# A change to a kernel

A Trainium2 kernel in raw Bass. Each change is traced through the code before it is run; then its result is given, and at the end why.

## The inputs

The reference program's inputs, by name, type and shape:

~~~text
L0_attn_x: float32 [2, 1024, 128]
L0_attn_Wq: float32 [128, 128]
L0_attn_Wk: float32 [128, 128]
L0_attn_Wv: float32 [128, 128]
L0_attn_Wbeta: float32 [128, 32]
L0_attn_bbeta: float32 [32]
L0_attn_Wo: float32 [128, 128]
L0_attn_bo: float32 [128]
L0_attn_ln_gamma: float32 [128]
L0_attn_ln_beta: float32 [128]
L0_ffn_router_w: float32 [8, 128]
L0_ffn_w1: float32 [8, 128, 512]
L0_ffn_w2: float32 [8, 512, 128]
L0_c: float32 [2, 128]
L0_wmod: float32 [128, 768]
~~~

## The kernel

This version passes the check below. Parts that the changes do not touch are left out, as marked.

~~~python
import numpy as np
import concourse.bass as bass
from concourse import mybir
from contextlib import ExitStack
F32 = mybir.dt.float32
BF16 = mybir.dt.bfloat16
U32 = mybir.dt.uint32
ALU = mybir.AluOpType
ACT = mybir.ActivationFunctionType
AX = mybir.AxisListType
P = 128
B, S, DM = 2, 1024, 128
H, DH, C = 16, 8, 2
HC = H * C
ROPE_HALF = DH // 2
NE, FF = 8, 512
TOPK = 2
NTOK = B * S
PAIRS = NTOK * TOPK
# ... lines 20 to 23 left out
TG = 4
GPB = S // (TG * P)
GROUPS = B * GPB
BLK = 32
BPT = P // BLK
# ... lines 29 to 38 left out
GT = TG * P
RW = DM + 2
CM = CAP - 1
CT = CM // P
ARENA = 24064
ROWS = 12 * 512
FA = (CT + 1) // 2
CH = 1 + FA * P
NHALF = [(0, CH), (CH, CAP - CH)]
# ... lines 48 to 57 stand in the diff
    _at += _w
NCONST = _at
WALL = 3 * DM + HC
ROWV = 3 * DM + HC
def constants():
    c = np.zeros((P, NCONST), np.float32)
    p = np.arange(P)
    r, t = p[:, None], p[None, :]
    same = r // BLK == t // BLK
    c[:, COL["ident"]] = np.eye(P)
# ... lines 68 to 79 left out
    c[:, COL["smask"]] = (p // (C * DH))[:, None] == (np.arange(SW) // E1)[None, :]
    c[:, COL["tri"]] = r < t
    c[:, COL["spread"]] = r % (HALF * C) == t // DH
    col = np.arange(TG * 2 * BPT)[None, :] // BPT
    c[:, COL["tile_half"]] = (p // (HALF * C))[:, None] == col
    c[:, COL["blk"]] = (p // BLK)[:, None] == np.arange(BPT)[None, :]
    inv = (1.0 / 10000.0 ** (np.arange(0, DH, 2, dtype=np.float32) / np.float32(DH))).astype(np.float32)
    ang = (np.arange(S, dtype=np.float32)[:, None] * inv[None, :]).astype(np.float32)
    tab = lambda f: np.tile(f(ang).astype(np.float32).reshape(S // P, P, ROPE_HALF).transpose(1, 0, 2).reshape(P, -1), (1, B))
    c[:, COL["cos"]] = tab(np.cos)
# ... lines 90 to 96 stand in the diff
VECTOR_OUT = [g for g in OUT_ORDER if g not in POOL_OUT]
class Event:
    def __init__(self, sem, per, ahead):
        self.sem, self.per, self.ahead = sem, per, per if ahead else 0
    def now(self, step, k=None):
        return step * self.per + (self.ahead + (self.per if k is None else k))
    def before(self, step, k=None):
        assert self.ahead
        return step * self.per + (self.per if k is None else k)
class Part:
    def __init__(self, g, step, lo, hi, banks):
        self.g, self.step, self.lo, self.hi = g, step, lo, hi
        self.n = hi - lo
        self.tiles = range(lo, hi)
        self.T_y, self.T_o, self.T_n, self.T_l, self.T_h = banks
        self.stats = 2 * (2 * lo + 1) if lo else 0
def program(nc, x_d, wall_d, wo_d, rows_d, rwt_d, w1_d, w2_d, ct_d, wmod_d, const_d, bo_d, out_d):
# ... lines 114 to 121 stand in the diff
        return w2_d[bass.ds(e, 1), :, :].rearrange("e (f p) h -> p (e f) h", p=P)
    ctx = ExitStack()
    with ctx:
        def sb(name, shape, dt=F32):
            return ctx.enter_context(nc.sbuf_tensor(name, shape, dt))
        def sem(name):
            return ctx.enter_context(nc.semaphore(name))
        ahead_of = {"dve": [], "act": [], "pe": [], "pool": [], "sp": []}
        def event(name, per, ahead=None):
            e = Event(sem(name), per, ahead)
            if ahead:
                ahead_of[ahead].append(e)
            return e
        const = sb("const", [P, NCONST])
        K = {n: const[:, s] for n, s in COL.items()}
# ... lines 137 to 158 left out
        gate_b = sb("gate_b", [P, B, GPB, DM])
# ... lines 160 to 164 left out
        def carver():
            at = [0]
            def carve(*shape):
                n = int(np.prod(shape))
                v = arena[:, at[0]:at[0] + n]
                at[0] += n
                assert at[0] <= ARENA
                names = "abcd"[:len(shape)]
                return v.rearrange(f"p ({' '.join(names)}) -> p {' '.join(names)}", **dict(zip(names, shape)))
            return carve
        carve = carver()
        X = sb("X", [P, GROUPS, TG * DM])
# ... lines 177 to 226 left out
        row = sb("row", [P, TG, TOPK, RW])
        lg = sb("lg", [P, TG, NE])
        mx = sb("mx", [P, TG, NE])
        ix = sb("ix", [P, TG, NE], U32)
        ef = sb("ef", [P, TG, TOPK])
        oh = sb("oh", [P, TG, TOPK, NE])
        msk = sb("msk", [P, TG, NE], BF16)
        pre = sb("pre", [P, TG + 1, NE], BF16)
        rm = sb("rm", [P, TG, TOPK, NE])
        rk = sb("rk", [P, TG, TOPK])
        ov = sb("ov", [P, TG, TOPK])
# ... lines 238 to 243 stand in the diff
        w0 = sb("w0", [P, TG])
        carve = carver()
        w1t = sb("w1t", [P, 2, FF])
        w2t = sb("w2t", [P, 2, FT, DM])
        xb = carve(2, CT, RW)
        lastx = sb("lastx", [NE, RW])
        last_p = sb("last_p", [P, 2, DM])
# ... lines 251 to 257 stand in the diff
        orow = carve(2, CT, DM)
# ... lines 259 to 264 stand in the diff
        T4 = ps[:, 4, :]
        T5 = ps[:, 5, :]
        T6 = ps[:, 6, :]
# ... lines 268 to 277 left out
        s_filled = sem("dram_filled")
# ... lines 279 to 284 left out
        s_trib = sem("tri_done")
# ... lines 286 to 352 left out
        lg_done = event("logits_done", 1)
        mx_done = event("top_done", TG)
        ix_done = event("top_index", TG)
# ... lines 356 to 368 stand in the diff
        w2_in = [event(f"w2_in{u}", 16) for u in range(2)]
        xb_in = [event(f"xb_in{u}", 16) for u in range(2)]
        s_lastx, s_lastT, s_lastT_sb = sem("last_in"), sem("last_T"), sem("last_T_sb")
        bT_ps = [event(f"slots_T_ps{u}", 1) for u in range(2)]
        bT_done = [event(f"slots_T{u}", 3, "dve") for u in range(2)]
        meta_done = [event(f"slot_meta{u}", 1) for u in range(2)]
        up_ps = [event(f"up_ps{u}", 2 * FT, "pe") for u in range(2)]
        hid_done = [event(f"hidden{u}", 2 * FT, "act") for u in range(2)]
        r_ps = [event(f"rows_ps{u}", CT, "pe") for u in range(2)]
        last_done = [event(f"last_products{u}", FT, "dve") for u in range(2)]
        r_done = [event(f"rows_done{u}", CT + 1, "dve") for u in range(2)]
        osc = [event(f"rows_out{u}", 16 * CT) for u in range(2)]
# ... lines 381 to 388 stand in the diff
        def whole(g):
            return Part(g, g, 0, TG, (T6, T7, T4, T4, T5))
        half_a = Part(GROUPS - 1, GROUPS - 1, 0, TG // 2, (T4, T5, T4, T4, T5))
        half_b = Part(GROUPS - 1, GROUPS, TG // 2, TG, (T6, T7, T6, T6, T7))
        def rope_table(name, g):
            v = K[name].rearrange("p (g t d) -> p g t d", g=GROUPS, t=TG)[:, bass.ds(g, 1), :, :]
# ... lines 395 to 402 stand in the diff
        def apart(eng):
            eng.sem_inc(s_apart, 1)
        def start_ahead(eng, who):
# ... lines 406 to 408 left out
        def _(sp):
            sp.dma_start(X[:, 0].rearrange("p (t c) -> p t c", c=DM), x_v[0]).then_inc(s_x0, 16)
# ... lines 411 to 418 left out
            sp.dma_start(X[:, 1:].rearrange("p g (t c) -> p (g t) c", c=DM),
# ... lines 420 to 422 left out
                sp.dma_start(w1t[:, u, :], w1_v(u)).then_inc(w1_in[u].sem, 16)
                sp.dma_start(w2t[:, u], w2_v(u)).then_inc(w2_in[u].sem, 16)
            sp.wait_ge(s_fillms, 3)
# ... lines 426 to 432 stand in the diff
                sp.sem_inc(rows_left.sem, 1)
            sp.wait_ge(scat.sem, scat.now(GROUPS - 1))
            def slots(e):
                return disp_d[bass.ds(e * CAP, CM), :].rearrange("(p a) c -> p (a c)", a=CT)
            sp.dma_start(xb[:, 0, :, :].rearrange("p a c -> p (a c)"), slots(0)).then_inc(xb_in[0].sem, 16)
            sp.dma_start(lastx[:], disp_d[0:NE * CAP, :].rearrange("(e s) c -> e s c", s=CAP)[:, CM, :]).then_inc(s_lastx, 16)
            sp.dma_start(xb[:, 1, :, :].rearrange("p a c -> p (a c)"), slots(1)).then_inc(xb_in[1].sem, 16)
            def next_slots(u, i):
                sp.wait_ge(bT_ps[u].sem, bT_ps[u].now(i))
                sp.wait_ge(meta_done[u].sem, meta_done[u].now(i))
                sp.dma_start(xb[:, u, :, :].rearrange("p a c -> p (a c)"), slots(i * 2 + (u + 2))).then_inc(xb_in[u].sem, 16)
            def outs_gone(u, i):
                sp.wait_ge(osc[u].sem, osc[u].now(i))
                sp.sem_inc(outs_left[u].sem, 1)
            for i in range(NE // 2 - 1):
# ... lines 448 to 451 left out
                sp.wait_ge(r_ps[0].sem, r_ps[0].now(i))
                sp.dma_start(w2t[:, 0], w2_v(i * 2 + 2)).then_inc(w2_in[0].sem, 16)
                outs_gone(0, i)
                sp.wait_ge(up_ps[1].sem, up_ps[1].now(i))
                sp.dma_start(w1t[:, 1, :], w1_v(i * 2 + 3)).then_inc(w1_in[1].sem, 16)
# ... lines 457 to 467 stand in the diff
                else:
                    sp.wait_ge(s_yo, VECTOR_OUT.index(g) + 1)
                sp.dma_start(out_v[g], yo[:, g]).then_inc(s_out, 16)
            sp.wait_ge(s_out, 16 * GROUPS)
        @block.gpsimd
        def _(pool):
            g_ = nc.gpsimd
            g_.memset(half_neg[:], -0.5).then_inc(s_ms, 1)
            g_.memset(one_neg[:], -1.0).then_inc(s_ms, 1)
            g_.memset(ones_row[:], 1.0).then_inc(s_ms, 1)
            g_.memset(ones_col[:], 1.0).then_inc(s_ms, 1)
            g_.memset(ones_b[:], 1.0).then_inc(s_ms, 1)
            start_ahead(pool, "pool")
            pool.wait_ge(s_ms, 5)
            def inv_std(p, n):
                pool.wait_ge(stats_b.sem, stats_b.now(p.g, p.stats + (n + 1) * (2 * p.n + 1)))
                g_.tensor_tensor(rstd[:, 0, p.lo:p.hi], ve[:, 0, p.lo:p.hi], half_neg[:, 0, p.lo:p.hi], ALU.pow).then_inc(rstd_done.sem, 1)
            def gated_rows(p):
# ... lines 486 to 492 stand in the diff
                pool.wait_ge(prow_done.sem, prow_done.now(p.step))
                apart(pool)
                for t in p.tiles:
                    for k in range(TOPK):
                        pool.indirect_dma_start(disp_d, bass.IndirectOffsetOnAxis(ap=idx[:, t, k:k + 1], axis=0),
                                                row[:, t, k, :], None, bounds_check=ROWS - 1, oob_is_err=False).then_inc(scat.sem, 16)
            def group_table(v, g, tiles=TG):
                return v[:].rearrange("p b g c -> p (b g) c")[:, bass.ds(g, 1), :].to_broadcast([P, tiles, DM])
            def rows_of(v, g):
                return v[:, bass.ds(g, 1), :].rearrange("p g (t c) -> p (g t) c", c=DM)
            def rope_products(g):
                pool.wait_ge(raw_done.sem, raw_done.now(g))
                uv = raw[:, :, 0:2 * DM].rearrange("p t (h r d) -> p t h r d", r=2, d=ROPE_HALF)
                g_.tensor_tensor(m3[:], uv[:, :, :, 0, :], rope_table("sin", g), ALU.mult).then_inc(rope_b.sem, 1)
                g_.tensor_tensor(m4[:], uv[:, :, :, 1, :], rope_table("cos", g), ALU.mult).then_inc(rope_b.sem, 1)
            def residual_bias(g):
# ... lines 509 to 511 left out
                g_.tensor_tensor(x_, x_, group_table(attn_b, g), ALU.add).then_inc(xb_done.sem, 1)
            def query_factors(g):
                pool.wait_ge(ex_done.sem, ex_done.now(g))
                g_.tensor_tensor(fq[:], ex[:, 0:TG * HC].unsqueeze(2).to_broadcast([P, TG * HC, NSUB]),
                                 K["qmask"].unsqueeze(1).to_broadcast([P, TG * HC, NSUB]), ALU.mult).then_inc(fq_done.sem, 1)
            def keys_decayed(g):
                pool.wait_ge(phi_done.sem, phi_done.now(g))
                for t in range(TG):
                    f = ex[:, (2 * TG + t) * HC:(2 * TG + t + 1) * HC].rearrange("p (h c) -> p h c", c=C)
                    g_.tensor_tensor(ks[:, t], phi[:, t, H:2 * H, :].unsqueeze(2).to_broadcast([P, H, C, DH]),
                                     f.unsqueeze(3).to_broadcast([P, H, C, DH]), ALU.mult).then_inc(ks_done.sem, 1)
            def mask_states(g, t):
# ... lines 524 to 526 left out
                else:
                    pool.wait_ge(att_ps.sem, att_ps.before(g, TG - 1 + t))
                pairs = [P, BPT * 2, SW // PW, PW]
                g_.tensor_tensor(sbd[:, t % 2].rearrange("p j a (h w) -> p (j a) h w", w=PW),
                                 state[:, BPT * t:BPT * (t + 1)].rearrange("p j a w -> p (j a) w").unsqueeze(2).to_broadcast(pairs),
                                 K["smask"].rearrange("p (h w) -> p h w", w=PW).unsqueeze(1).to_broadcast(pairs), ALU.mult).then_inc(sbd_done.sem, 1)
# ... lines 533 to 559 left out
            for n, at in enumerate((slice(1, 2), slice(2, GROUPS + 1))):
                pool.wait_ge(stats_a.sem, stats_a.now(0 if n == 0 else GROUPS - 1))
                g_.tensor_tensor(rstd[:, at], ve[:, at], half_neg[:, at], ALU.pow).then_inc(s_rstd, 1)
# ... lines 563 to 568 left out
            residual_bias(0)
            for g in range(GROUPS - 1):
                pool_body(g, True)
# ... lines 572 to 597 stand in the diff
            act.preload_act_table_set("natural_log_exp_and_others")
            start_ahead(act, "act")
            act.wait_ge(s_cs, 1)
            a_.activation(c_e[:], c_s[:], ACT.Exp, scale=-1.0).then_inc(s_ce, 1)
            def rows_of(v, g):
                return v[:, bass.ds(g, 1), :].rearrange("p g (t c) -> p (g t) c", c=DM)
            def normalised(g):
                act.wait_ge(s_shift, 2 if g else 1)
                at = bass.ds(g + 1, 1)
                for t in range(TG):
                    a_.activation(n1[:, t, :], rows_of(X, g)[:, t, :], ACT.Identity, bias=shift[:, at, t],
                                  scale=rstd[:, at, t]).then_inc(n1_done.sem, 1)
            def layer_input(g):
                act.wait_ge(n1T.sem, n1T.now(g))
                act.wait_ge(s_modc_sb, 3)
                a_.activation(hT[:], T4, ACT.Identity, bias=modc[:, 0, bass.ds(g, 1)], scale=modc[:, 1, bass.ds(g, 1)]).then_inc(hT_done.sem, 1)
# ... lines 614 to 622 left out
            def factors(g):
# ... lines 624 to 628 left out
                a_.activation(ex[:], T4[:, 0:3 * TG * HC], ACT.Exp, scale=-1.0).then_inc(ex_done.sem, 1)
                if g:
                    act.wait_ge(st_done.sem, st_done.now(g - 1))
                a_.activation(dec[:], T4[:, 3 * TG * HC:3 * TG * HC + TG * 2 * BPT], ACT.Exp, scale=-1.0).then_inc(dec_done.sem, 1)
# ... lines 633 to 641 left out
            def keys_T(g):
                act.wait_ge(tk.sem, tk.now(g))
                a_.copy(kT[:], T4).then_inc(kT_done.sem, 1)
            def values(g):
# ... lines 646 to 649 left out
                for j in range(BPT):
                    a_.mul(vx[:, :, j, :], v1[:].rearrange("p t h e -> p t (h e)"), K["blk"][:, j:j + 1]).then_inc(vx_done.sem, 1)
# ... lines 652 to 665 left out
            def second_input(p):
                act.wait_ge(n2T.sem, n2T.now(p.step))
                at = bass.ds(p.g, 1)
# ... lines 669 to 745 left out
        def _(dve):
# ... lines 747 to 782 left out
                v_.tensor_tensor(m1[:], uv[:, :, :, 0, :], rope_table("cos", g), ALU.mult).then_inc(rope_a.sem, 1)
                v_.tensor_tensor(m2[:], uv[:, :, :, 1, :], rope_table("sin", g), ALU.mult).then_inc(rope_a.sem, 1)
# ... lines 785 to 816 left out
            def states(g, t, first=False):
                dve.wait_ge(u_ps.sem, u_ps.now(g, t + 1))
                for j in range(BPT):
                    n = BPT * t + j
                    for a in range(2):
# ... lines 822 to 831 left out
                        at = (2 * t + a) * BPT + j
# ... lines 833 to 850 left out
            def own_norm(p):
# ... lines 852 to 854 left out
                for t in p.tiles:
                    v_.scalar_tensor_tensor(z3[:, t, :], p.T_o[:, t * P:(t + 1) * P], mv[:, 0, t, 0:1], ag, ALU.subtract, ALU.mult).then_inc(z3_done.sem, 1)
                dve.wait_ge(rstd_done.sem, rstd_done.now(p.step, 1))
                dve.wait_ge(xb_done.sem, xb_done.now(p.g))
                for t in p.tiles:
                    dve.wait_ge(z3_done.sem, z3_done.now(p.g, t + 1))
                    v_.scalar_tensor_tensor(x2[:, t, :], z3[:, t, :], rstd[:, 0, t:t + 1], rows_of(X, p.g)[:, t, :], ALU.mult, ALU.add).then_inc(x2_done.sem, 1)
            def second_statistics(p):
                layernorm(x2, 0, stats_b.sem, stats_b.now(p.g, p.stats + 2 * p.n + 1), p.lo, p.hi,
                          ready=lambda t: (x2_done.sem, x2_done.now(p.g, t + 1)))
            def second_norm(p):
                dve.wait_ge(rstd_done.sem, rstd_done.now(p.step, 2))
                for t in p.tiles:
                    v_.tensor_scalar(n2[:, t, :], x2[:, t, :], mv[:, 0, t, 0:1], rstd[:, 0, t:t + 1], ALU.subtract, ALU.mult).then_inc(n2_done.sem, 1)
            def choice(p):
                at = slice(p.lo, p.hi)
                dve.wait_ge(lg_ps.sem, lg_ps.now(p.step))
                v_.tensor_copy(lg[:, at], p.T_l[:, 0:TG * NE].rearrange("p (t e) -> p t e", e=NE)[:, at]).then_inc(lg_done.sem, 1)
                dve.wait_ge(lg_done.sem, lg_done.now(p.step))
# ... lines 874 to 880 left out
                v_.tensor_tensor(dl[:, at], mx[:, at, 1], mx[:, at, 0], ALU.subtract).then_inc(dl_done.sem, 1)
                dve.wait_ge(ix_done.sem, ix_done.now(p.g, p.hi))
                v_.tensor_copy(ef[:, at], ix[:, at, 0:TOPK]).then_inc(choice_steps.sem, 1)
                if p.lo == 0:
                    v_.tensor_copy(pre[:, 0, :], pre[:, TG, :]).then_inc(pre_done.sem, 1)
                dve.wait_ge(choice_steps.sem, choice_steps.now(p.step, 1))
                v_.tensor_tensor(oh[:, at], K["iota"].unsqueeze(1).unsqueeze(1).to_broadcast([P, p.n, TOPK, NE]),
                                 ef[:, at].unsqueeze(3).to_broadcast([P, p.n, TOPK, NE]), ALU.is_equal).then_inc(choice_steps.sem, 1)
                dve.wait_ge(choice_steps.sem, choice_steps.now(p.step, 2))
                v_.tensor_tensor(msk[:, at], oh[:, at, 0, :], oh[:, at, 1, :], ALU.add).then_inc(choice_steps.sem, 1)
                dve.wait_ge(choice_steps.sem, choice_steps.now(p.step, 3))
                for t in p.tiles:
                    dve.wait_ge(pre_done.sem, pre_done.now(p.g, t + 1))
                    v_.tensor_tensor(pre[:, t + 1, :], pre[:, t, :], msk[:, t, :], ALU.add).then_inc(pre_done.sem, 1)
            def slot(p):
                at = slice(p.lo, p.hi)
                dve.wait_ge(rk_ps.sem, rk_ps.now(p.step))
# ... lines 898 to 900 left out
                f.then_inc(slot_steps.sem, 1)
                dve.wait_ge(slot_steps.sem, slot_steps.now(p.step, 1))
                v_.tensor_reduce(rk[:, at], rm[:, at], AX.X, ALU.add).then_inc(slot_steps.sem, 1)
                dve.wait_ge(slot_steps.sem, slot_steps.now(p.step, 2))
                v_.tensor_scalar(ov[:, at], rk[:, at], float(CAP), 1e6, ALU.is_ge, ALU.mult).then_inc(slot_steps.sem, 1)
                v_.scalar_tensor_tensor(sl[:, at], ef[:, at], float(CAP), rk[:, at], ALU.mult, ALU.add).then_inc(slot_steps.sem, 1)
                dve.wait_ge(slot_steps.sem, slot_steps.now(p.step, 4))
                dve.wait_ge(rows_left.sem, rows_left.before(p.g))
                v_.tensor_tensor(idx[:, at], sl[:, at], ov[:, at], ALU.add).then_inc(idx_done.sem, 1)
            def weights(p):
                at = slice(p.lo, p.hi)
                dve.wait_ge(de_done.sem, de_done.now(p.step))
                v_.tensor_scalar(dp[:, at], de[:, at], 1.0, None, ALU.add).then_inc(slot_steps.sem, 1)
                dve.wait_ge(slot_steps.sem, slot_steps.now(p.step, 5))
                v_.reciprocal(w0[:, at], dp[:, at]).then_inc(slot_steps.sem, 1)
# ... lines 916 to 922 stand in the diff
                v_.tensor_tensor(x_, x2[:, p.lo:p.hi, :], gh[:, p.lo:p.hi, :], ALU.add).then_inc(base_done.sem, 1)
            def dve_body(g, more):
                n = g + 1
# ... lines 926 to 937 left out
                if more:
                    dve.wait_ge(st_done.sem, st_done.now(g))
                    v_.tensor_scalar(state[:, 0], state[:, 0], K["keep"][:, bass.ds(n, 1)], None, ALU.mult).then_inc(carry_done.sem, 1)
# ... lines 941 to 951 left out
                    states(n, 1)
                    second_norm(whole(g))
                    choice(whole(g))
# ... lines 955 to 961 stand in the diff
                    own_norm(half_a)
                    normed(g, 2)
                    second_statistics(half_a)
# ... lines 965 to 982 left out
            v_.tensor_scalar(c_s[:], c_e[:], 1.0, None, ALU.add).then_inc(s_cs, 1)
# ... lines 984 to 986 left out
            v_.tensor_tensor(c_silu[:], cT[:], c_e[:], ALU.mult).then_inc(s_csilu, 1)
            dve.wait_ge(s_csilu, 1)
            v_.tensor_copy(c_rep[:], c_silu[:].unsqueeze(2).to_broadcast([P, B, P])).then_inc(s_crep, 1)
# ... lines 990 to 999 left out
            v_.tensor_scalar(modc[:, 1:4:2, :], modc[:, 1:4:2, :], 1.0, None, ALU.add).then_inc(s_modc_sb, 1)
            for g in range(1, GROUPS):
                statistics(g)
            clipped_logits(0)
            shifts(2, 2, GROUPS + 1)
            dve.wait_ge(s_const, 16)
            v_.tensor_copy(tri_b[:], K["tri"]).then_inc(s_trib, 1)
# ... lines 1007 to 1013 stand in the diff
            dve.wait_ge(s_modb, 1)
            for b in range(B):
# ... lines 1016 to 1026 left out
            v_.tensor_scalar(gsign[:], gv, 0.0, 2.0, ALU.is_ge, ALU.mult).then_inc(s_gate, 1)
            v_.tensor_scalar(gates[:], gv, -1.0, 0.25, ALU.mult, ALU.max).then_inc(s_gate, 1)
# ... lines 1029 to 1031 left out
            for n in range(2):
                v_.scalar_tensor_tensor(gates[:, :, n, :], gsign[:, :, n, :], -1.0, gabs[:, :, n, :], ALU.add, ALU.mult).then_inc(s_gate, 1)
# ... lines 1034 to 1037 left out
            for out_, j in ((attn_g, 1), (attn_b, 2)):
                v_.tensor_tensor(out_[:], per_group(gates[:, :, 0, :]),
                                 vecs[:, j * DM:(j + 1) * DM].unsqueeze(1).unsqueeze(1).to_broadcast([P, B, GPB, DM]), ALU.mult).then_inc(s_tables, 1)
            v_.tensor_copy(gate_b[:], per_group(gates[:, :, 1, :])).then_inc(s_tables, 1)
# ... lines 1042 to 1044 left out
            def last_slots():
                v_.memset(lastT[:, NE:NE + 1], 0.0).then_inc(s_lastT_sb, 1)
                dve.wait_ge(s_lastT, 1)
                v_.tensor_copy(lastT[:, 0:NE], T6[:, 0:NE]).then_inc(s_lastT_sb, 1)
                dve.wait_ge(s_lastT_sb, 2)
            def slots_T(u, i, e):
                dve.wait_ge(bT_ps[u].sem, bT_ps[u].now(i))
                dve.wait_ge(up_ps[u].sem, up_ps[u].before(i))
                v_.tensor_copy(bT[:, u, 1:513], T4).then_inc(bT_done[u].sem, 1)
                v_.tensor_copy(bT[:, u, 513:CAP], T5[:, 0:P]).then_inc(bT_done[u].sem, 1)
                if isinstance(e, int) and e == 0:
                    last_slots()
                v_.tensor_copy(bT[:, u, 0:1], lastT[:, e:e + 1] if isinstance(e, int) else lastT[:, bass.ds(e, 1)]).then_inc(bT_done[u].sem, 1)
            def slot_meta(u, i):
# ... lines 1059 to 1064 stand in the diff
                for a in range(lo, hi):
                    dve.wait_ge(r_ps[u].sem, r_ps[u].now(i, a + 1))
                    v_.tensor_scalar(orow[:, u, a, :], row_bank(u, a)[:, 0:P], meta[:, u, a, 1:2], None, ALU.mult).then_inc(r_done[u].sem, 1)
            def last_products(u, i):
                dve.wait_ge(w2_in[u].sem, w2_in[u].now(i))
                dve.wait_ge(hid_done[u].sem, hid_done[u].now(i, FT))
                v_.tensor_scalar(last_p[:, u], w2t[:, u, 0, :], hid[:, u, 0, 0:1], None, ALU.mult).then_inc(last_done[u].sem, 1)
                for f in range(1, FT):
                    dve.wait_ge(last_done[u].sem, last_done[u].now(i, f))
                    v_.scalar_tensor_tensor(last_p[:, u], w2t[:, u, f, :], hid[:, u, f, 0:1], last_p[:, u], ALU.mult, ALU.add).then_inc(last_done[u].sem, 1)
# ... lines 1075 to 1110 stand in the diff
            start_ahead(pe, "pe")
            pe.wait_ge(s_vec, 16)
            pe.wait_ge(s_ms, 5)
# ... lines 1114 to 1116 left out
            for n, j in enumerate((0, 1, 3, 4)):
                f = mm(ps[:, 0, n * B:(n + 1) * B], wmod[:, j * DM:(j + 1) * DM], c_silu[:], start=True, stop=True)
# ... lines 1119 to 1121 left out
            def tr(out, in_, **kw):
                return nc.tensor.transpose(out, in_, ident[0:in_.shape[0], 0:in_.shape[0]])
# ... lines 1124 to 1142 left out
            def exponents(g):
# ... lines 1144 to 1146 left out
                mm(T4[:, 448:448 + BPT], rv, K["blk"], start=True, stop=True).then_inc(sum_ps.sem, 1)
# ... lines 1148 to 1214 left out
            def scores(g, t):
                pe.wait_ge(w_done.sem, w_done.now(g, t) if t else w_done.before(g))
                apart(pe)
                def head_groups(w, j, st, mv_, **kw):
                    at = w * P
# ... lines 1220 to 1236 left out
            def output_T(p):
                pe.wait_ge(y_done.sem, y_done.now(p.g, p.hi))
# ... lines 1239 to 1248 left out
            def out_project(p):
                pe.wait_ge(yT_done.sem, yT_done.now(p.step))
# ... lines 1251 to 1259 left out
            def route(p):
                pe.wait_ge(h2T_done.sem, h2T_done.now(p.step))
# ... lines 1262 to 1264 left out
                for t in p.tiles:
                    f = tr(p.T_h[:, t * P:(t + 1) * P], h2T[:, t * P:(t + 1) * P])
                f.then_inc(h2_ps.sem, 1)
            def ranks(p):
                pe.wait_ge(lg_done.sem, lg_done.now(p.step))
                pe.wait_ge(pre_done.sem, pre_done.now(p.g, p.hi + 1))
                rk_o = p.T_l[:, 64 + p.lo * NE:64 + p.hi * NE]
                mm(rk_o, tri_b[:], msk[:, p.lo:p.hi].rearrange("p t e -> p (t e)"), start=True, stop=False)
                mm(rk_o, ones_b[:], pre[:, p.lo:p.hi, :].rearrange("p t e -> p (t e)"), start=False, stop=True).then_inc(rk_ps.sem, 1)
            def pe_body(g, more):
# ... lines 1275 to 1281 stand in the diff
                    project(n)
                attention(g, 1)
                tile_ahead(g, 3)
# ... lines 1285 to 1304 left out
                else:
                    pe.wait_ge(slot_steps.sem, slot_steps.before(g))
                    pe.wait_ge(row_done.sem, row_done.before(g))
# ... lines 1308 to 1325 left out
            pe.wait_ge(s_crep, 1)
            for b in range(B):
                mm(ps[:, 2 + 4 * b, :], c_rep[:, b, :], wmod[:, 0:512], start=True, stop=True)
# ... lines 1329 to 1335 stand in the diff
            decayed_query_T(0)
            pe.wait_ge(s_gate, 2)
            adds(0, 0, first=True)
# ... lines 1339 to 1341 left out
            for g in range(GROUPS - 1):
                pe_body(g, True)
            pe_body(GROUPS - 1, False)
            def slots_T(u, i):
# ... lines 1346 to 1348 left out
                else:
                    pe.wait_ge(bT_done[1].sem, bT_done[1].before(i))
# ... lines 1351 to 1353 left out
            def up(u, i, lo, hi):
                if lo == 0:
                    pe.wait_ge(w1_in[u].sem, w1_in[u].now(i))
                    pe.wait_ge(bT_done[u].sem, bT_done[u].now(i))
                for k in range(lo, hi):
                    f, n = UPS[k]
                    c0, cn = NHALF[n]
                    if k >= 4:
                        pe.wait_ge(hid_done[u].sem, hid_done[u].now(i, k - 3))
                    elif u:
                        pe.wait_ge(hid_done[0].sem, hid_done[0].now(i, 5 + k))
                    else:
                        pe.wait_ge(hid_done[1].sem, hid_done[1].before(i, 5 + k))
                    mm(ps[:, k % 4, 0:cn], w1t[:, u, f * P:(f + 1) * P], bT[:, u, c0:c0 + cn], start=True, stop=True).then_inc(up_ps[u].sem, 1)
            def down(u, i, lo, hi):
                if lo == 0:
# ... lines 1370 to 1376 stand in the diff
                            pe.wait_ge(r_done[0].sem, r_done[0].now(i, made_))
                        else:
                            pe.wait_ge(r_done[1].sem, r_done[1].before(i, made_))
# ... lines 1380 to 1386 stand in the diff
            def expert(u, i, after):
                up(u, i, 0, UPS_A)
                down(u, i, 0, FA)
# ... lines 1390 to 1411 stand in the diff
    from concourse.bass_utils import run_bass_kernel_spmd as _run
    a = {k: np.asarray(v) for k, v in inputs.items()}
    arrays = {
        "x": a["L0_attn_x"],
        "wall": np.concatenate([a["L0_attn_Wq"], a["L0_attn_Wk"], a["L0_attn_Wv"], a["L0_attn_Wbeta"]], axis=1),
        "wo": a["L0_attn_Wo"],
        "rows": np.concatenate([a["L0_attn_bo"], a["L0_attn_ln_gamma"], a["L0_attn_ln_beta"], a["L0_attn_bbeta"]])[None, :],
# ... lines 1419 to 1433 left out
~~~

## The check

Each version is built for the chip and then run in the instruction-level simulator with its race detector on. The run must end, and the outputs must be finite and agree with the reference within bounds. A version can fail by a data race, a semaphore race, a deadlock, NaN or inf, wrong values, a read of memory that it has not written, or a refusal by the build. The simulator fills memory that was never written with NaN and refuses most reads of bytes that still belong to an earlier tile. The race detector takes semaphore waits and drains, with what follows from them, as order. Queue order serves between TensorE's matmuls and transposes, except in the row-tile case below; on another engine it does not order a compute instruction's write after an earlier compute instruction's read, whatever the distance. It also counts as data races, when nothing orders them, two engines on one PSUM bank and 32-partition quadrant, reads included; two matmuls from different row tiles of one tiling mode into one bank and quadrant; and two Pool instructions in which different Q7 cores both read or both write the same 16 partitions, the cores being counted from each operand's start partition. A wait on an engine's compute instruction covers its earlier compute instructions. Most reads of SBUF or PSUM bytes last written under another tensor's name are refused, padding included.

## Change 1, to the kernel above

~~~diff
--- before.py
+++ after.py
@@ -48,10 +48,12 @@
 FT = FF // P
 UPS = [(f, n) for n in range(2) for f in range(FT)]
 UPS_A = FT + 1
-LAST_AT = CT - 2
+def last_at(e):
+    return CT - 2 if e < NE - 1 else FA - 1
 _widths = [("ident", P), ("gk", NSUB * P), ("own", P), ("cq", P), ("ck", P), ("kbias", NSUB),
            ("qmask", NSUB), ("later", P), ("hmask", HG), ("smask", SW), ("tri", P), ("spread", P), ("tile_half", TG * 2 * BPT), ("blk", BPT),
-           ("cos", GROUPS * TG * ROPE_HALF), ("sin", GROUPS * TG * ROPE_HALF), ("keep", GROUPS), ("iota", NE), ("pid", TG * TOPK)]
+           ("cos", GROUPS * TG * ROPE_HALF), ("sin", GROUPS * TG * ROPE_HALF), ("keep", GROUPS), ("iota", NE), ("pid", TG * TOPK), ("to_token", TG * TOPK),
+           ("skip_last", 2)]
 COL, _at = {}, 0
 for _n, _w in _widths:
     COL[_n] = slice(_at, _at + _w)
@@ -90,7 +92,9 @@
     c[:, COL["sin"]] = tab(np.sin)
     c[:, COL["keep"]] = (np.arange(GROUPS) % GPB != 0)[None, :]
     c[:, COL["iota"]] = np.arange(NE)[None, :]
-    c[:, COL["pid"]] = (PAIRS // P) * r + np.arange(TG * TOPK)[None, :]
+    c[:, COL["pid"]] = TG * TOPK * r + np.arange(TG * TOPK)[None, :]
+    c[:, COL["to_token"]] = PAIRS + TG * r + np.arange(TG * TOPK)[None, :] // TOPK - c[:, COL["pid"]]
+    c[:, COL["skip_last"]] = np.where((p == NE - 1)[:, None] == np.array([True, False])[None, :], 1e6, 0.0)
     return c
 OUT_ORDER = list(range(GROUPS))
 POOL_OUT = OUT_ORDER[1::4]
@@ -114,8 +118,9 @@
     x_v = x_d.rearrange("b (g t p) c -> (b g) p t c", t=TG, p=P)
     out_v = out_d.rearrange("b (g t p) c -> (b g) p t c", t=TG, p=P)
     disp_d = nc.dram_tensor("dispatched", [ROWS, RW], F32, kind="Internal").ap()
-    pair_d = nc.dram_tensor("pair_out", [PAIRS, DM], F32, kind="Internal").ap()
-    pair_v = pair_d.rearrange("(p g n) c -> g p (n c)", g=GROUPS, p=P)
+    pair_d = nc.dram_tensor("pair_out", [PAIRS + NTOK, DM], F32, kind="Internal").ap()
+    pair_v = pair_d[0:PAIRS, :].rearrange("(g p n) c -> g p (n c)", g=GROUPS, p=P)
+    token_v = pair_d[PAIRS:PAIRS + NTOK, :].rearrange("(g p n) c -> g p (n c)", g=GROUPS, p=P)
     def w1_v(e):
         return w1_d[bass.ds(e, 1), :, :].rearrange("e p f -> p (e f)")
     def w2_v(e):
@@ -238,6 +243,8 @@
         sl = sb("sl", [P, TG, TOPK])
         idx = sb("idx", [P, TG, TOPK], U32)
         pid = sb("pid", [P, TG, TOPK])
+        to_tok = sb("to_tok", [P, TG, TOPK])
+        shifted = sb("shifted", [P, TG, TOPK])
         dl = sb("dl", [P, TG])
         de = sb("de", [P, TG])
         dp = sb("dp", [P, TG])
@@ -251,7 +258,7 @@
         ones_col = sb("ones_col", [P, 1])
         lastT = sb("lastT", [P, NE + 1])
         lastO = sb("lastO", [P, NE])
-        lastR = sb("lastR", [NE, DM])
+        lastR = sb("lastR", [NE, 2, DM])
         bT = carve(2, CAP)
         hid = carve(2, FT, CAP)
         meta = sb("meta", [P, 2, CT, 2])
@@ -259,6 +266,15 @@
         yb = carve(GROUPS, TG, TOPK, DM)
         ys = carve(GROUPS, TG, DM)
         yo = carve(GROUPS, TG, DM)
+        yt = carve(GROUPS, TG, DM)
+        row_gate = carve(CT, DM)
+        gate_d = carve(DM)
+        last_gate = carve(DM)
+        row_id = sb("row_id", [P, CT])
+        second = sb("second", [P, CT])
+        last_id = sb("last_id", [NE, 1])
+        last_b = sb("last_b", [NE, 1])
+        last_idx = sb("last_idx", [NE, 2], U32)
         ps = ctx.enter_context(nc.psum_tensor("ps", [P, 8, 512], F32))
         S_ps = ps[:, 0:NHG, 0:P]
         D_ps = ps[:, 0:NHG, P:2 * P]
@@ -356,13 +372,13 @@
         choice_steps = event("choice_steps", 3)
         pre_done = event("prefix_done", TG + 1)
         rk_ps = event("rank_ps", 1)
-        slot_steps = event("slot_steps", 6, "dve")
+        slot_steps = event("slot_steps", 7, "dve")
         idx_done = event("slot_index", 1)
         dl_done = event("logit_gap", 1)
         de_done = event("gap_exp", 1)
         wrow_done = event("row_weights", 2)
         prow_done = event("row_ids", 1)
-        pid_next = event("ids_next", 1)
+        pid_next = event("ids_next", 2)
         scat = event("dispatched_rows", 16 * TG * TOPK)
         rows_left = event("rows_left", 1, "sp")
         w1_in = [event(f"w1_in{u}", 16) for u in range(2)]
@@ -381,8 +397,11 @@
         outs_left = [event(f"outs_left{u}", 1, "sp") for u in range(2)]
         s_lastO, s_lastR, s_lastS = sem("last_out_T"), sem("last_out_rows"), sem("last_rows_out")
         s_yb = [sem(f"pairs_in{g}") for g in range(GROUPS)]
-        s_ys, s_yg, s_yo = sem("pairs_sum"), sem("pairs_gated"), sem("out_ready")
-        s_pys, s_pyg, s_pyo = sem("pool_pairs_sum"), sem("pool_pairs_gated"), sem("pool_out_ready")
+        s_yt = [sem(f"tokens_in{g}") for g in range(GROUPS)]
+        s_rowgate = sem("gates_of_last_expert")
+        s_prep = sem("last_rows_prepared")
+        s_ys, s_yo = sem("pairs_combined"), sem("out_ready")
+        s_pys, s_pyo = sem("pool_pairs_combined"), sem("pool_out_ready")
         s_out = sem("out_written")
         def made(n, a):
             return 2 * (n - 1) + a + 1
@@ -395,8 +414,8 @@
             return v.rearrange("p g t d -> p (g t) d").unsqueeze(2).to_broadcast([P, TG, 2 * H, ROPE_HALF])
         def row_bank(u, a):
             return ps[:, 6 + (u * CT + a) % 2, :]
-        def rows_made(a):
-            return a + 1 + (a > LAST_AT)
+        def rows_made(e, a):
+            return a + 1 + (a > last_at(e))
         def output_gate(g):
             return gate_b[:].rearrange("p b g c -> p (b g) c")[:, g:g + 1, :].to_broadcast([P, TG, DM])
         block = ctx.enter_context(nc.Block())
@@ -426,7 +445,7 @@
             for n in range(12):
                 sp.dma_start(disp_d[512 * n:512 * n + 512, :].rearrange("(p a) c -> p (a c)", a=4),
                               fill[:].rearrange("p a c -> p (a c)")).then_inc(s_filled, 16)
-            for n in range(4):
+            for n in range((PAIRS + NTOK) // 1024):
                 sp.dma_start(pair_d[1024 * n:1024 * n + 1024, :].rearrange("(p a) c -> p (a c)", a=8), zero[:]).then_inc(s_filled, 16)
             for g in range(GROUPS - 1):
                 sp.wait_ge(scat.sem, scat.now(g))
@@ -457,11 +476,13 @@
                 sp.wait_ge(r_ps[1].sem, r_ps[1].now(i))
                 sp.dma_start(w2t[:, 1], w2_v(i * 2 + 3)).then_inc(w2_in[1].sem, 16)
                 outs_gone(1, i)
-            for u in range(2):
-                sp.wait_ge(osc[u].sem, osc[u].now(NE // 2 - 1))
-            sp.wait_ge(s_lastS, 16)
+            sp.wait_ge(osc[0].sem, osc[0].now(NE // 2 - 1) + 16)
             for g in range(GROUPS):
                 sp.dma_start(yb[:, g].rearrange("p t k c -> p (t k c)"), pair_v[g]).then_inc(s_yb[g], 16)
+            sp.wait_ge(osc[1].sem, osc[1].now(NE // 2 - 1))
+            sp.wait_ge(s_lastS, 16)
+            for g in OUT_ORDER:
+                sp.dma_start(yt[:, g].rearrange("p t c -> p (t c)"), token_v[g]).then_inc(s_yt[g], 16)
             for g in OUT_ORDER:
                 if g in POOL_OUT:
                     sp.wait_ge(s_pyo, POOL_OUT.index(g) + 1)
@@ -486,7 +507,7 @@
                 pool.wait_ge(row_done.sem, row_done.now(p.step, 1))
                 g_.tensor_tensor(gh[:, p.lo:p.hi], row[:, p.lo:p.hi, 0, 0:DM], group_table(gate_b, p.g, p.n), ALU.mult).then_inc(gh_done.sem, 1)
             def dispatch(p):
-                pool.wait_ge(s_filled, 16 * 16)
+                pool.wait_ge(s_filled, 16 * 18)
                 pool.wait_ge(row_done.sem, row_done.now(p.step))
                 pool.wait_ge(idx_done.sem, idx_done.now(p.step))
                 pool.wait_ge(wrow_done.sem, wrow_done.now(p.step))
@@ -572,26 +593,35 @@
             pool_body(GROUPS - 1, False)
             def rows_out(u, i, lo, hi):
                 for a in range(lo, hi):
-                    pool.wait_ge(r_done[u].sem, r_done[u].now(i, rows_made(a)))
+                    pool.wait_ge(r_done[u].sem, r_done[u].now(i, rows_made(2 * i + u, a)))
                     apart(pool)
                     pool.indirect_dma_start(pair_d, bass.IndirectOffsetOnAxis(ap=meta[:, u, a, 0:1].bitcast(U32), axis=0),
-                                            orow[:, u, a, :], None, bounds_check=PAIRS - 1, oob_is_err=False).then_inc(osc[u].sem, 16)
+                                            orow[:, u, a, :], None, bounds_check=PAIRS + NTOK - 1, oob_is_err=False).then_inc(osc[u].sem, 16)
             for i in range(NE // 2 - 1):
                 rows_out(0, i, 0, CT)
                 rows_out(1, i, 0, CT)
             rows_out(0, NE // 2 - 1, 0, CT)
-            rows_out(1, NE // 2 - 1, 0, CT - 1)
-            pool.wait_ge(s_lastR, 2)
-            pool.indirect_dma_start(pair_d, bass.IndirectOffsetOnAxis(ap=lastx[:, DM:DM + 1].bitcast(U32), axis=0),
-                                    lastR[:], None, bounds_check=PAIRS - 1, oob_is_err=False).then_inc(s_lastS, 16)
-            rows_out(1, NE // 2 - 1, CT - 1, CT)
+            def last_rows_out(n):
+                pool.wait_ge(s_prep, 3)
+                pool.wait_ge(s_lastR, n + 1)
+                apart(pool)
+                pool.indirect_dma_start(pair_d, bass.IndirectOffsetOnAxis(ap=last_idx[:, n:n + 1], axis=0),
+                                        lastR[:, n, :], None, bounds_check=PAIRS + NTOK - 1, oob_is_err=False).then_inc(osc[0].sem if n == 0 else s_lastS, 16)
+            last_rows_out(0)
+            rows_out(1, NE // 2 - 1, 0, FA)
+            last_rows_out(1)
+            rows_out(1, NE // 2 - 1, FA, CT)
             for n, g in enumerate(POOL_OUT):
                 pool.wait_ge(s_yb[g], 16)
                 g_.tensor_tensor(ys[:, g], yb[:, g, :, 0, :], yb[:, g, :, 1, :], ALU.add).then_inc(s_pys, 1)
-                pool.wait_ge(s_pys, n + 1)
-                g_.tensor_tensor(ys[:, g], ys[:, g], output_gate(g), ALU.mult).then_inc(s_pyg, 1)
-                pool.wait_ge(s_pyg, n + 1)
-                g_.tensor_tensor(yo[:, g].rearrange("p t c -> p (t c)"), ys[:, g].rearrange("p t c -> p (t c)"), X[:, g], ALU.add).then_inc(s_pyo, 1)
+                pool.wait_ge(s_pys, 3 * n + 1)
+                g_.tensor_tensor(ys[:, g], ys[:, g], output_gate(g), ALU.mult).then_inc(s_pys, 1)
+                pool.wait_ge(s_pys, 3 * n + 2)
+                g_.tensor_tensor(ys[:, g].rearrange("p t c -> p (t c)"), ys[:, g].rearrange("p t c -> p (t c)"), X[:, g], ALU.add).then_inc(s_pys, 1)
+            for n, g in enumerate(POOL_OUT):
+                pool.wait_ge(s_pys, 3 * n + 3)
+                pool.wait_ge(s_yt[g], 16)
+                g_.tensor_tensor(yo[:, g], ys[:, g], yt[:, g], ALU.add).then_inc(s_pyo, 1)
         @block.scalar
         def _(act):
             a_ = nc.scalar
@@ -916,7 +946,10 @@
                 dve.wait_ge(slot_steps.sem, slot_steps.now(p.step, 6))
                 v_.tensor_copy(row[:, at, 0, DM + 1], w0[:, at]).then_inc(wrow_done.sem, 1)
                 v_.tensor_tensor(row[:, at, 1, DM + 1], w0[:, at], de[:, at], ALU.mult).then_inc(wrow_done.sem, 1)
-                v_.tensor_copy(row[:, at, :, DM:DM + 1].bitcast(U32).rearrange("p t k o -> p t (k o)"), pid[:, at]).then_inc(prow_done.sem, 1)
+                v_.scalar_tensor_tensor(shifted[:, at], ef[:, at], float(NE - 1), to_tok[:, at], ALU.is_equal, ALU.mult).then_inc(slot_steps.sem, 1)
+                dve.wait_ge(slot_steps.sem, slot_steps.now(p.step, 7))
+                v_.tensor_tensor(row[:, at, :, DM:DM + 1].bitcast(U32).rearrange("p t k o -> p t (k o)"), shifted[:, at], pid[:, at],
+                                 ALU.add).then_inc(prow_done.sem, 1)
             def residual(p):
                 dve.wait_ge(gh_done.sem, gh_done.now(p.step))
                 x_ = rows_of(X, p.g)[:, p.lo:p.hi, :]
@@ -955,7 +988,8 @@
                     slot(whole(g))
                     weights(whole(g))
                     dve.wait_ge(prow_done.sem, prow_done.now(g))
-                    v_.tensor_scalar(pid[:], pid[:], float(TG * TOPK), None, ALU.add).then_inc(pid_next.sem, 1)
+                    v_.tensor_scalar(pid[:], pid[:], float(GT * TOPK), None, ALU.add).then_inc(pid_next.sem, 1)
+                    v_.tensor_scalar(to_tok[:], to_tok[:], float(-GT), None, ALU.add).then_inc(pid_next.sem, 1)
                     dve.wait_ge(pid_next.sem, pid_next.now(g))
                     residual(whole(g))
                 else:
@@ -1007,7 +1041,8 @@
             v_.tensor_copy(later_b[:], K["later"]).then_inc(s_trib, 1)
             v_.tensor_copy(ident_b[:], ident).then_inc(s_trib, 1)
             v_.tensor_copy(pid[:], K["pid"].rearrange("p (t k) -> p t k", k=TOPK)).then_inc(s_trib, 1)
-            dve.wait_ge(s_trib, 4)
+            v_.tensor_copy(to_tok[:], K["to_token"].rearrange("p (t k) -> p t k", k=TOPK)).then_inc(s_trib, 1)
+            dve.wait_ge(s_trib, 5)
             rope_products(0)
             block_rates(0)
             rotated(0)
@@ -1059,6 +1094,31 @@
                 dve.wait_ge(xb_in[u].sem, xb_in[u].now(i))
                 dve.wait_ge(outs_left[u].sem, outs_left[u].before(i))
                 v_.tensor_copy(meta[:, u], xb[:, u, :, DM:RW]).then_inc(meta_done[u].sem, 1)
+            def last_indices():
+                dve.wait_ge(s_lastx, 16)
+                v_.tensor_copy(last_id[:], lastx[:, DM:DM + 1].bitcast(U32)).then_inc(s_prep, 1)
+                dve.wait_ge(s_prep, 1)
+                for n in range(2):
+                    v_.tensor_tensor(last_idx[:, n:n + 1], last_id[:], K["skip_last"][0:NE, n:n + 1], ALU.add).then_inc(s_prep, 1)
+                v_.tensor_scalar(last_b[:], last_id[:], float(PAIRS + NTOK // B), None, ALU.is_ge).then_inc(s_prep, 1)
+                v_.tensor_tensor(gate_d, gate_b[:, 1, 0, :], gate_b[:, 0, 0, :], ALU.subtract).then_inc(s_prep, 1)
+                v_.memset(lastO[:], 0.0).then_inc(s_prep, 1)
+                dve.wait_ge(s_prep, 6)
+                v_.scalar_tensor_tensor(last_gate[0:NE], gate_d[0:NE], last_b[:], gate_b[0:NE, 0, 0, :], ALU.mult, ALU.add).then_inc(s_prep, 1)
+            def row_gates():
+                dve.wait_ge(meta_done[1].sem, meta_done[1].now(NE // 2 - 1))
+                v_.tensor_copy(row_id[:], meta[:, 1, :, 0].bitcast(U32)).then_inc(s_rowgate, 1)
+                dve.wait_ge(s_rowgate, 1)
+                v_.tensor_scalar(second[:], row_id[:], float(PAIRS + NTOK // B), None, ALU.is_ge).then_inc(s_rowgate, 1)
+                dve.wait_ge(s_rowgate, 2)
+                for a in range(CT):
+                    v_.scalar_tensor_tensor(row_gate[:, a, :], gate_d, second[:, a:a + 1], gate_b[:, 0, 0, :], ALU.mult, ALU.add).then_inc(s_rowgate, 1)
+            def gated_rows_of_last(i, lo, hi):
+                for a in range(lo, hi):
+                    dve.wait_ge(s_rowgate, a + 3)
+                    dve.wait_ge(r_ps[1].sem, r_ps[1].now(i, a + 1))
+                    v_.scalar_tensor_tensor(orow[:, 1, a, :], row_bank(1, a)[:, 0:P], meta[:, 1, a, 1:2], row_gate[:, a, :],
+                                            ALU.mult, ALU.mult).then_inc(r_done[1].sem, 1)
             def rows(u, i, lo, hi):
                 if lo == 0:
                     dve.wait_ge(meta_done[u].sem, meta_done[u].now(i))
@@ -1075,36 +1135,47 @@
             def last_out(u, i):
                 at = i * 2 + u
                 v_.tensor_copy(lastO[:, at:at + 1] if isinstance(i, int) else lastO[:, bass.ds(at, 1)],
-                               row_bank(u, LAST_AT)[:, P:P + 1]).then_inc(r_done[u].sem, 1)
+                               row_bank(u, last_at(at))[:, P:P + 1]).then_inc(r_done[u].sem, 1)
             def expert(u, i, after):
                 last_products(u, i)
                 rows(u, i, 0, FA)
                 if after:
                     slot_meta(*after[:2])
                     slots_T(*after)
-                rows(u, i, FA, LAST_AT + 1)
+                rows(u, i, FA, CT - 1)
                 last_out(u, i)
             slots_T(0, 0, 0)
             slot_meta(0, 0)
+            last_indices()
             for i in range(NE // 2 - 1):
                 expert(0, i, (1, i, i * 2 + 1))
-                rows(0, i, LAST_AT + 1, CT)
+                rows(0, i, CT - 1, CT)
                 expert(1, i, (0, i + 1, i * 2 + 2))
-                rows(1, i, LAST_AT + 1, CT)
+                rows(1, i, CT - 1, CT)
             i = NE // 2 - 1
             expert(0, i, (1, i, NE - 1))
-            rows(0, i, LAST_AT + 1, CT)
-            expert(1, i, None)
+            rows(0, i, CT - 1, CT)
+            row_gates()
             dve.wait_ge(s_lastO, 1)
-            v_.tensor_scalar(lastR[:], T4[0:NE, 0:P], lastx[:, DM + 1:RW], None, ALU.mult).then_inc(s_lastR, 2)
-            rows(1, i, LAST_AT + 1, CT)
+            v_.tensor_scalar(lastR[:, 0, :], T4[0:NE, 0:P], lastx[:, DM + 1:RW], None, ALU.mult).then_inc(s_lastR, 1)
+            last_products(1, i)
+            gated_rows_of_last(i, 0, FA)
+            last_out(1, i)
+            dve.wait_ge(s_lastO, 2)
+            dve.wait_ge(s_prep, 7)
+            v_.scalar_tensor_tensor(lastR[:, 1, :], T5[0:NE, 0:P], lastx[:, DM + 1:RW], last_gate[0:NE], ALU.mult, ALU.mult).then_inc(s_lastR, 1)
+            gated_rows_of_last(i, FA, CT)
             for n, g in enumerate(VECTOR_OUT):
                 dve.wait_ge(s_yb[g], 16)
                 v_.tensor_tensor(ys[:, g], yb[:, g, :, 0, :], yb[:, g, :, 1, :], ALU.add).then_inc(s_ys, 1)
-                dve.wait_ge(s_ys, n + 1)
-                v_.tensor_tensor(ys[:, g], ys[:, g], output_gate(g), ALU.mult).then_inc(s_yg, 1)
-                dve.wait_ge(s_yg, n + 1)
-                v_.tensor_tensor(yo[:, g].rearrange("p t c -> p (t c)"), ys[:, g].rearrange("p t c -> p (t c)"), X[:, g], ALU.add).then_inc(s_yo, 1)
+                dve.wait_ge(s_ys, 3 * n + 1)
+                v_.tensor_tensor(ys[:, g], ys[:, g], output_gate(g), ALU.mult).then_inc(s_ys, 1)
+                dve.wait_ge(s_ys, 3 * n + 2)
+                v_.tensor_tensor(ys[:, g].rearrange("p t c -> p (t c)"), ys[:, g].rearrange("p t c -> p (t c)"), X[:, g], ALU.add).then_inc(s_ys, 1)
+            for n, g in enumerate(VECTOR_OUT):
+                dve.wait_ge(s_ys, 3 * n + 3)
+                dve.wait_ge(s_yt[g], 16)
+                v_.tensor_tensor(yo[:, g], ys[:, g], yt[:, g], ALU.add).then_inc(s_yo, 1)
         @block.tensor
         def _(pe):
             mm = nc.tensor.matmul
@@ -1275,7 +1346,7 @@
                 n = g + 1
                 tile_ahead(g, 2)
                 if more:
-                    pe.wait_ge(slot_steps.sem, slot_steps.before(g))
+                    pe.wait_ge(slot_steps.sem, slot_steps.before(g, 6))
                     pe.wait_ge(row_done.sem, row_done.before(g))
                     norm_T(n)
                     logit_bias()
@@ -1329,7 +1400,7 @@
                 f = mm(ps[:, 3 + 4 * b, 0:256], c_rep[:, b, :], wmod[:, 512:768], start=True, stop=True)
             f.then_inc(s_modb, 1)
             pe.wait_ge(s_small, 32)
-            pe.wait_ge(s_trib, 4)
+            pe.wait_ge(s_trib, 5)
             exponents(0)
             query_T(0)
             key_T(0)
@@ -1370,7 +1441,7 @@
                     pe.wait_ge(w2_in[u].sem, w2_in[u].now(i))
                 for a in range(lo, hi):
                     if a >= 2:
-                        pe.wait_ge(r_done[u].sem, r_done[u].now(i, rows_made(a - 2)))
+                        pe.wait_ge(r_done[u].sem, r_done[u].now(i, rows_made(2 * i + u, a - 2)))
                     else:
                         made_ = CT + (a if a + 1 < 2 else 1)
                         if u:
@@ -1380,7 +1451,7 @@
                     for f in range(FT):
                         pe.wait_ge(hid_done[u].sem, hid_done[u].now(i, UPS.index((f, int(a >= FA))) + 1))
                         m = mm(row_bank(u, a)[:, 0:P], hid[:, u, f, 1 + a * P:1 + (a + 1) * P], w2t[:, u, f, :], start=(f == 0), stop=(f == FT - 1))
-                    if a == LAST_AT:
+                    if a == last_at(2 * i + u):
                         pe.wait_ge(last_done[u].sem, last_done[u].now(i))
                         m = mm(row_bank(u, a)[:, P:P + 1], last_p[:, u], ones_col[:], start=True, stop=True)
                     m.then_inc(r_ps[u].sem, 1)
@@ -1390,22 +1461,28 @@
                 if after:
                     slots_T(*after)
                 up(u, i, UPS_A, len(UPS))
-                down(u, i, FA, LAST_AT + 1)
+                down(u, i, FA, CT - 1)
             slots_T(0, 0)
             pe.wait_ge(s_lastx, 16)
             tr(T6[:, 0:NE], lastx[:, 0:DM]).then_inc(s_lastT, 1)
             for i in range(NE // 2 - 1):
                 expert(0, i, (1, i))
-                down(0, i, LAST_AT + 1, CT)
+                down(0, i, CT - 1, CT)
                 expert(1, i, (0, i + 1))
-                down(1, i, LAST_AT + 1, CT)
+                down(1, i, CT - 1, CT)
             i = NE // 2 - 1
             expert(0, i, (1, i))
-            down(0, i, LAST_AT + 1, CT)
-            expert(1, i, None)
-            down(1, i, LAST_AT + 1, CT)
-            pe.wait_ge(r_done[1].sem, r_done[1].now(i, rows_made(LAST_AT) + 1))
+            down(0, i, CT - 1, CT)
+            up(1, i, 0, 1)
+            pe.wait_ge(r_done[0].sem, r_done[0].now(i, rows_made(NE - 2, CT - 2) + 1))
             tr(T4[0:NE, 0:P], lastO[:]).then_inc(s_lastO, 1)
+            up(1, i, 1, UPS_A)
+            down(1, i, 0, FA)
+            up(1, i, UPS_A, len(UPS) - 1)
+            pe.wait_ge(r_done[1].sem, r_done[1].now(i, rows_made(NE - 1, FA - 1) + 1))
+            tr(T5[0:NE, 0:P], lastO[:]).then_inc(s_lastO, 1)
+            up(1, i, len(UPS) - 1, len(UPS))
+            down(1, i, FA, CT)
 _OUT = ((B, S, DM), "float32")
 def kernel(**inputs):
     import concourse.bacc as _bacc
~~~

### Trace

1. Hunks in order.
   - `LAST_AT` becomes `last_at(e)`; const gains `to_token` and `skip_last`; `pid` is renumbered.
   - `pair_d` grows to PAIRS+NTOK rows; `pair_v` is re-laid; `token_v` is new.
   - New `to_tok`, `shifted`; `lastR` becomes [NE,2,DM]; arena carves `yt`, `row_gate`, `gate_d`, `last_gate`; small row and index tiles.
   - `slot_steps` 6 to 7, `pid_next` 1 to 2; new `s_yt`, `s_rowgate`, `s_prep`; gated sems merged into `s_ys`, `s_pys`.
   - SP: 18 fills, early `yb` loads, later `yt` loads.
   - Pool: wider bounds, two last-row scatters, split output sum.
   - DVE: token ids, `last_indices`, `row_gates`, `gated_rows_of_last`, new tail.
   - PE: `before(g, 6)`, `s_trib` 5, two transposes of `lastO` into T4 and T5.

2. Sizes. `bT[:, u, 513:CAP]` takes P columns, so CAP=641, CM=640, CT=5, FA=3, NHALF=[(0,385),(385,256)], FT=4, UPS_A=5. GROUPS=4, PAIRS=4096, NTOK=2048. `last_at` is 3 for experts 0 to 6 and 2 for expert 7.

3. Ids. `pid` is 8r+n and grows by GT*TOPK=1024 per group, matching "(g p n)" with n=8. `to_token` is 4096+4r+n//2-pid; per group the token id grows 512 and pid 1024, so the step is -512 = `-GT`. For ef=7 the sum is 4096+512g+4r+t, matching `token_v` with n=4. Batch 1 starts at group 2: 4096+1024 = `PAIRS + NTOK // B`. All values are exact in fp32. A token's two experts differ, so each token row has at most one writer; the unwritten pair row keeps its zero fill. Fills: 6144/1024=6, plus 12, is 18, matching `16 * 18`.

4. Are `shifted`, `pid`, `to_tok` ordered? `shifted` raises slot_steps to 7 and DVE waits 7 before the add. The updates follow `prow_done.now(g)`, which covers both reads, and raise `pid_next` by two, awaited as 2g+2. Halves a and b use disjoint tiles. Next group's `shifted` write follows the same prow wait. Closed.

5. `slot_steps.before(g, 6)` is 7g+6, and `now(g-1, 6)` is 7(g-1)+7+6, the same: `w0` of the previous group, as earlier. The other branch keeps `before(g)`, now one step later. `shifted` waits on no PE work that stands behind PE's wait for it, so no cycle arises.

6. `skip_last`: the inner test is `(p == 7) == [True, False]`. Column 0 is 1e6 only at p=7; column 1 is 1e6 at every p except 7. Does the second scatter overwrite experts 0 to 6 with gated rows? No: their indices exceed 6143 and `oob_is_err=False` drops them.

7. `s_prep`: last_id 1, indices 2 and 3, last_b 4, gate_d 5, memset 6, last_gate 7. DVE waits 1, then 6; Pool waits 3; the later read of `last_gate` waits 7. The memset of `lastO` precedes every `last_out` by the wait on 6, so the first transpose reads zeros in column 7, not NaN.

8. Arena: xb 1300, bT 1282, hid 5128, orow 1280, yb 4096, ys 2048, yo 2048, yt 2048, row_gate 640, gates 256: 20126 of 24064. Do early `gate_d` writes hit bytes still used by attention? DVE has passed `bT_ps[0]`, which follows PE's use of `xb`, SP's wait on all dispatches, and Pool's dispatch. DVE's own residual reads are covered by `dve.wait_ge(s_lastT_sb, 2)`, and Pool's `gh` by `gh_done`. Earlier ACT results were consumed along those chains; the first carve itself is left out.

9. Expert 7 on PE and DVE. DVE ends expert 6 with a=3, last_out (r_done 5), a=4, then row_gates. PE does `up(1,3,0,1)`, which waits bT_done[1], so T4 and T5 are already evacuated; it waits r_done[0] count 5 and transposes to T4. DVE waits s_lastO 1, writes lastR[:,0], then last_products after hid_done[1] 4. PE's up 1 to 4 supplies those. Down a=0,1,2 go to banks 7, 6, 7; a=2 waits r_done[1] 1, which DVE's a=0 gives, and last_done 4, already issued. No cycle.

10. Bank 7 suspicion: a=4 also uses bank 7, waiting `rows_made(7, 2)`=3, but the fourth increment is `last_out`, reading column P of bank 7. Does PE collide with it? Before `down(1, i, FA, CT)` PE waited `rows_made(NE - 1, FA - 1) + 1`=4 for the T5 transpose, so `last_out` has finished. PE reaches it since up 5 and 6 need only hid_done 2 and 3. Closed.

11. `last_out` overwrites lastO column 7 after the T4 transpose read it: DVE waited s_lastO 1. T5 and T4 get no later PE write. Gated rows: s_rowgate is 1, 2, then a+3, matching the waits. Each instruction has one PSUM input, legal for VectorE by the Trainium skill's page on PSUM. The orow slots are free because `meta_done[1].now(3)` follows `outs_left[1].before(3)`.

12. Pool: rows_made for expert 7 is 1,2,3,5,6, total CT+1=6, agreeing with r_done. osc[0] ends at 4*80+16=336, which SP awaits in full; osc[1] ends at 320. The Trainium skill's page on DMA says only a full count shows landing; here every shared sum is awaited in full.

13. SP loads `yb` while expert 7's scatters may still run. Rows of experts 1, 3, 5 were awaited in `outs_gone(1, 2)` at 240; experts 0, 2, 4, 6 and rows 0 to 6 of the first last scatter are in the 336. Expert 7's rows carry ids from 4096 up, while `pair_v` ends at 4095, so actual bytes are disjoint. Would a detector that charges a scatter with all of `pair_d` object? The Trainium skill does not say how a race is counted there. Byte-wise there is no overlap.

14. Empty slots: the id in `fill` is left out; an id between 4096 and 6143 would now land. The printed lines do not show it, so the verdict does not rest on it.

15. Tail: s_ys reaches 3n+1, 3n+2, 3n+3 for each n, each awaited before the next read; `yt` is guarded by s_yt[g], after osc[1] 320 and s_lastS 16. The sum is gate*(pairs) + X + gated token row, as the reference needs. Writes to `yo` precede s_yo and s_pyo.

16. Counts, banks, ids and waits all close. The riskiest new access is the `pair_v` load beside expert 7's scatters, closed by ids of at least PAIRS and `osc[0].now(NE // 2 - 1) + 16`. A residual risk is a data race if the scatter is charged with its whole target; the unseen fill id comes second. The forecast is a pass.

Verdict before the run: it passes the check (chance of passing: 74 in 100).

### Result

The version passed the check. It also gave the right result on a Trainium2 chip.

## Why change 1 passed

A near version failed with a semaphore race:

~~~text
SemaphoreRace: Pool (I-646) increments semaphore 240:last_rows_out from 16 to 32 and is not ordered after SP (I-154)'s wait for it >= 16, which can be met by Pool (I-625) (incremented it to 16) and also by this update: on hardware the wait may pass after either.
~~~

From that version to this one:

~~~diff
--- before.py
+++ after.py
@@ -477,10 +477,9 @@
                 sp.dma_start(w2t[:, 1], w2_v(i * 2 + 3)).then_inc(w2_in[1].sem, 16)
                 outs_gone(1, i)
-            sp.wait_ge(osc[0].sem, osc[0].now(NE // 2 - 1))
-            sp.wait_ge(s_lastS, 16)
+            sp.wait_ge(osc[0].sem, osc[0].now(NE // 2 - 1) + 16)
             for g in range(GROUPS):
                 sp.dma_start(yb[:, g].rearrange("p t k c -> p (t k c)"), pair_v[g]).then_inc(s_yb[g], 16)
             sp.wait_ge(osc[1].sem, osc[1].now(NE // 2 - 1))
-            sp.wait_ge(s_lastS, 32)
+            sp.wait_ge(s_lastS, 16)
             for g in OUT_ORDER:
                 sp.dma_start(yt[:, g].rearrange("p t c -> p (t c)"), token_v[g]).then_inc(s_yt[g], 16)
@@ -608,5 +607,5 @@
                 apart(pool)
                 pool.indirect_dma_start(pair_d, bass.IndirectOffsetOnAxis(ap=last_idx[:, n:n + 1], axis=0),
-                                        lastR[:, n, :], None, bounds_check=PAIRS + NTOK - 1, oob_is_err=False).then_inc(s_lastS, 16)
+                                        lastR[:, n, :], None, bounds_check=PAIRS + NTOK - 1, oob_is_err=False).then_inc(osc[0].sem if n == 0 else s_lastS, 16)
             last_rows_out(0)
             rows_out(1, NE // 2 - 1, 0, FA)
~~~

The place that could most easily break is the count of the two last-row scatters, because SP needs them at different times: the first before the `yb` loads, the second before the `yt` loads.

In the near version both raised `s_lastS` by 16. SP waited for 16 and later for 32, and nothing ordered the second scatter's increment after SP's first wait or after the first scatter's increment. The message names that pair: the increment "from 16 to 32" is not ordered after SP's wait for `>= 16`, which either update can meet. The rule comes from the message; the Trainium skill's DMA page gives the hardware ground, since only a full count shows that data has landed when DMAs share a semaphore.

Here `osc[0].sem if n == 0 else s_lastS` separates the two. `s_lastS` gets one increment of 16. `osc[0]` ends at 4*80+16 = 336, and `osc[0].now(NE // 2 - 1) + 16` waits for all of it, with no later increment.

The earlier SP waits on `osc[0]`, at 80, 160 and 240, are also safe. After each one SP raises `outs_left[0]`; `slot_meta` waits on that before the next `meta`, which the next rows, and so their scatters, need.

The trace in hindsight. Step 12 decided it: the totals 336 and 320 are right, and 336 is awaited in full. Step 12 passes over the `outs_gone` waits at 80, 160 and 240 on `osc[0]` and does not show that later increments follow them; the `outs_left` handshake does. It also does not say why the two scatters are given separate semaphores. Step 13's doubt is settled for this checker: the `pair_v` loads beside expert 7's scatters raised no race. Step 14 rested on a left-out fill id; the right result shows no harm from it in these runs. Step 8 could not see the first carve, and the pass raised no objection there.

To carry over. When one wait is split so that a reader starts after the first of two DMAs, check that the second DMA's increment is ordered after the first wait or after the increments that this wait counts, or goes to another semaphore, and recount every wait on the semaphore that takes the moved increment.
